# A change to a kernel

A Trainium2 kernel in raw Bass. Each change is traced through the code before it is run; then its result is given, and at the end why.

## The inputs

From the reference program:

~~~python
kernel_name = 'mk_conv_preact_d1_conv_nchw256_3b7cc1'
_drawn_inputs = setup_inputs
def setup_inputs(seed: int = 0):
    np.random.seed(seed)
    _w = jnp.asarray
    def _rec_inputs():
        import jax
        import jax.numpy as jnp
        _gk = jax.random.key(seed)
        x = -0.0003957 + 1 * jax.random.normal(jax.random.fold_in(_gk, 1), (16, 256, 56, 56), jnp.float32)
        return x
    x = _rec_inputs()
    def _L0_conv_setup():
        import jax, jax.numpy as jnp
        import numpy as np
        from jax import lax
        EPS = 0.0001
        K, STRIDE, PAD = (3, 1, 1)
        def _conv_nchw(x, w, stride, pad):
            return lax.conv_general_dilated(x, w, window_strides=(stride, stride), padding=[(pad, pad), (pad, pad)], dimension_numbers=('NCHW', 'OIHW', 'NCHW'))
        key = jax.random.key(seed)
        ks = jax.random.split(key, 6)
        N, C, H, W = (16, 256, 56, 56)
        Cout = 256
        return {'x': jax.random.normal(ks[0], (N, C, H, W), jnp.float32), 'bn_gamma': jax.random.uniform(ks[1], (C,), jnp.float32, 0.5, 1.5), 'bn_beta': jax.random.normal(ks[2], (C,), jnp.float32) * 0.1, 'conv_w': jax.random.normal(ks[3], (Cout, C, K, K), jnp.float32) * (1.0 / np.sqrt(C * K * K)), 'conv_b': jax.random.normal(ks[4], (Cout,), jnp.float32) * 0.01, 'beta_conv_b': jax.random.normal(ks[5], (1,), jnp.float32) * 0.01}
    _L0_conv_all = _L0_conv_setup()
    _L0_conv_in = {k: v for k, v in _L0_conv_all.items() if k in ('bn_gamma', 'bn_beta', 'conv_w', 'conv_b', 'beta_conv_b', )}
    del _L0_conv_all
    return {
        "x": x,
        "L0_conv_bn_gamma": _L0_conv_in["bn_gamma"],
        "L0_conv_bn_beta": _L0_conv_in["bn_beta"],
        "L0_conv_conv_w": _L0_conv_in["conv_w"],
        "L0_conv_conv_b": _L0_conv_in["conv_b"],
        "L0_conv_beta_conv_b": _L0_conv_in["beta_conv_b"],
    }
def setup_inputs(seed=0):
    import zlib
    import numpy as np
    out = dict(_drawn_inputs(seed))
    spreads = {}
    factors = {'L0_conv_conv_b': 8.0}
    for name, (base, spread) in spreads.items():
        noise = np.random.default_rng([zlib.crc32(name.encode()), seed]).standard_normal(out[name].shape)
        drawn = base * np.exp(spread * noise) if base else spread * noise
        out[name] = jnp.asarray(drawn.astype(out[name].dtype))
    for name, factor in factors.items():
        out[name] = (out[name] * factor).astype(out[name].dtype)
    return out
~~~

## The kernel

This version passes the check below. Parts that the changes do not touch are left out, as marked.

~~~python
from contextlib import ExitStack
import concourse.bass as bass
from concourse import mybir
F32 = mybir.dt.float32
F16 = mybir.dt.float16
U32 = mybir.dt.uint32
ALU = mybir.AluOpType
ACT = mybir.ActivationFunctionType
AX = mybir.AxisListType
P = 128
NI, C, H, W = 16, 256, 56, 56
CT = C // P
HR = H // 2
HPX = HR * W
J = W // 4
N = HR * J
K6 = 6
G4 = 2 * CT
UP = 60
GROUP = 8
GN_EPS, BN_EPS = 1e-5, 1e-4
SROWS = 7
SN = SROWS * W
SCH = HPX // SN
VPLANE = {0: 0, 5: 1, 1: 2, 2: 3, 3: 4, 4: 5}
BANKS = (1, 3, 2, 4, 0, 5)
C_GROUP, C_SEL, C_TRI, C_COUNT = 0, P, P + 15, P + 15 + P
C_WIDTH = C_COUNT + W
def conv_preact(nc, x, w_t, gamma, beta, conv_b, beta_b, consts, map_rows, out):
    x_v = x.rearrange("n (c p) (h r) w -> n c h p (r w)", p=P, h=2)
    out_v = out.rearrange("n (c p) (h r) w -> n c h p (r w)", p=P, h=2)
    x_pairs = x_v[1:NI - 1].rearrange("(i k) c h p f -> i k c h p f", k=2)
    w_v = w_t.rearrange("(c p) t o -> p c (t o)", p=P)
    with ExitStack() as ctx:
        def sb(name, shape, dt=F32):
            return ctx.enter_context(nc.sbuf_tensor(name, shape, dt))
        def sem(name):
            return ctx.enter_context(nc.semaphore(name))
        xb = sb("xb", [P, 2, G4, HPX])
        U = sb("U", [P, CT, 2, K6, 3, C], F16)
        V = sb("V", [P, 2, CT, K6, (H + 2) * J], F16)
        u = sb("u", [P, HR, UP], F16)
        T = sb("T", [P, K6, N], F16)
        T4 = sb("T4", [P, 4, N], F16)
        cq = sb("cq", [P, 4, N], F16)
        aq = sb("aq", [P, 2, N], F16)
        r = sb("r", [P, CT, HPX])
        ssum = sb("ssum", [P, HPX])
        shi = sb("shi", [P, HPX], F16)
# ... lines 50 to 64 left out
        mxb = sb("mxb", [P, C])
        scl = sb("scl", [P, C])
        inv_s = sb("inv_s", [P, CT])
        neg_inv = sb("neg_inv", [P, CT])
        st = sb("st", [P, 2, CT, 8, 6])
# ... lines 70 to 74 left out
        AB = sb("AB", [P, NI, 2, CT])
        eps = sb("eps", [P, 2])
        ab = sb("ab", [P, 2, 2, CT])
        scratch = V[:, :, :, :, :].rearrange("p a c k n -> p (a c k n)").bitcast(F32)
        wt = scratch[:, 0:CT * 9 * C].rearrange("p (c a b o) -> p c a b o", c=CT, a=3, b=3)
        wtmp = scratch[:, CT * 9 * C:CT * 9 * C + 6 * 3 * C].rearrange("p (k a o) -> p k a o", k=6, a=3)
        acc = ctx.enter_context(nc.psum_tensor("acc", [P, K6, 512], F32))
        csum = ctx.enter_context(nc.psum_tensor("csum", [P, 512], F32))
        box = ctx.enter_context(nc.psum_tensor("box", [P, 512], F32))
        w_in, vec_in, cst_in = sem("w_in"), sem("vec_in"), sem("cst_in")
        x_in = [[sem(f"x_in{a}{g}") for g in range(G4)] for a in range(2)]
        x_out = [[sem(f"x_out{a}{g}") for g in range(G4)] for a in range(2)]
        stats_read, aggr_done, mv_done = sem("stats_read"), sem("aggr_done"), sem("mv_done")
        wmax, wall, wrow, wscale = sem("wmax"), sem("wall"), sem("wrow"), sem("wscale")
        w_pool, w_act, scale_ready = sem("w_pool"), sem("w_act"), sem("scale_ready")
        step, dev_ready, grp = sem("step"), sem("dev_ready"), sem("grp")
        var_ready, root_out, coef_ready = (
            sem(s) for s in ("var_ready", "root_out", "coef_ready"))
        pads, weights_ready = sem("pads"), sem("weights_ready")
        ab_ready, u_ready, t_ready, t4_ready, cq_done, aq_done, v_ready = (
            sem(s) for s in ("ab_ready", "u_ready", "t_ready", "t4_ready", "cq_done", "aq_done", "v_ready"))
        hi_ready, lo_ready = sem("hi_ready"), sem("lo_ready")
        abs_done, q_ready, s_ready, cs_done, cs8_ready, crow_in = (
            sem(s) for s in ("abs_done", "q_ready", "s_ready", "cs_done", "cs8_ready", "crow_in"))
        hpart, hsum_ready, box_done, bm_ready, bm_stored = (
            sem(s) for s in ("hpart", "hsum_ready", "box_done", "bm_ready", "bm_stored"))
        bmap_in = [sem(f"bmap_in{h}") for h in range(2)]
        m13_done, m24_done, m05_done, ev13, sd_done, y05_done, y_done, scaled, added = (
            sem(s) for s in ("m13_done", "m24_done", "m05_done", "ev13", "sd_done", "y05_done",
                             "y_done", "scaled", "added"))
        WA = 12
        WP = 15
        STAT_LOADS = 16 * (NI // 2)
        def arrived(n, parity):
            return STAT_LOADS + 8 * (n - parity)
        def at_least(eng, s, value):
            if not (isinstance(value, int) and value <= 0):
                eng.wait_ge(s, value)
        def columns_of_u(first, step, count):
            return u[:, :, first:first + 4 * J].rearrange(
                "p r (j q) -> p q r j", q=4)[:, 0:(count - 1) * step + 1:step]
        def planes(t):
            return t.rearrange("p q (r j) -> p q r j", j=J)
        block = ctx.enter_context(nc.Block())
        @block.sync
        def _(sp):
            def stat_loads(i, even):
                for o, a in enumerate((1, 0)):
                    for g in range(G4):
                        if not isinstance(i, int):
                            sp.wait_ge(stats_read, 8 * i - 8 + G4 * o + g + 1)
                        sp.dma_start(xb[:, a, g, :], x_v[even + a, g % 2, g // 2])\
                          .then_inc(x_in[a][g], 16)
            stat_loads(0, NI - 2)
            with sp.Fori(1, NI // 2) as i:
                stat_loads(i, i * -2 + (NI - 2))
            def crow_load(m):
                sp.wait_ge(cs8_ready, m + 1)
                at_least(sp, hsum_ready, m)
                for k in range(2 * SCH):
                    sp.dma_start(crow[SROWS * k:SROWS * (k + 1), 1:W + 1],
                                 cs8[k:k + 1, :].rearrange("a (r w) -> a r w", w=W)).then_inc(crow_in, 16)
            def store(n, a, g):
                sp.wait_ge(added, 4 * n + g + 1)
                sp.dma_start(out_v[n, g % 2, g // 2], xb[:, a, g, :]).then_inc(x_out[a][g], 16)
            def load(n, a, g, pair, ahead):
                src = x_v[n] if pair is None else x_pairs[pair + ahead // 2, ahead % 2]
                sp.wait_ge(x_out[a][g], 8 * (n - a))
                sp.dma_start(xb[:, a, g, :], src[g % 2, g // 2]).then_inc(x_in[a][g], 16)
            def image(n, a, loads, last_loads, prep, first=False, pair=None):
                sp.wait_ge(bm_ready, n + 1)
                sp.dma_start(map_rows[n].rearrange("(h i r j) -> h r i j", h=2, i=4, r=HR)[0],
                             bm[0:HR]).then_inc(bm_stored, 16)
                sp.dma_start(map_rows[n].rearrange("(h i r j) -> h r i j", h=2, i=4, r=HR)[1],
                             bm[HR:H]).then_inc(bm_stored, 16)
                sp.wait_ge(bm_stored, 32 * n + 32)
                for h in range(2):
                    if not first:
                        sp.wait_ge(scaled, 4 * n - 2 + 2 * h)
                    sp.dma_start(bmap[:, h, :],
                                 map_rows[bass.ds(n, 1), h * HPX:(h + 1) * HPX].to_broadcast([P, HPX]))\
                      .then_inc(bmap_in[h], 16)
                if not first:
                    store(n - 1, 1 - a, 3)
                    if last_loads:
                        load(n + 1, 1 - a, 3, pair, 2 - a)
                for g in range(3):
                    if prep and g == 2:
                        crow_load(n + 1)
                    store(n, a, g)
                    if loads:
                        load(n + 2, a, g, pair, 3 - a)
# ... lines 167 to 179 left out
        def _(pool):
            done = [0]
            def after_own():
                pool.wait_ge(w_pool, done[0])
            def signal(ins):
                ins.then_inc(w_pool, 1)
                done[0] += 1
# ... lines 187 to 212 left out
            for a in range(2):
                for ci in range(CT):
                    for e in (0, (H + 1) * J):
                        last = nc.gpsimd.memset(V[:, a, ci, :, e:e + J], 0.0)
                        last.then_inc(weights_ready, 1)
            def add_x(n, a, g):
                pool.wait_ge(scaled, 4 * n + g + 1)
                xv = xb[:, a, g, :].rearrange("p (r j i) -> p r j i", j=J, i=4)
                yv = y[:, g % 2].rearrange("p i (r j) -> p r j i", j=J)
                nc.gpsimd.tensor_tensor(xv, xv, yv, ALU.add).then_inc(added, 1)
            def sum_rest(m, h):
                pool.wait_ge(hi_ready, 2 * m + h + 1)
                nc.gpsimd.tensor_tensor(slo[:, :], ssum[:, :], shi[:, :], ALU.subtract).then_inc(lo_ready, 1)
            def image(n, a, prep=True, first=False):
                if not first:
                    add_x(n - 1, 1 - a, 3)
                add_x(n, a, 0)
                if prep:
                    sum_rest(n + 1, 0)
                add_x(n, a, 1)
                if prep:
                    sum_rest(n + 1, 1)
                add_x(n, a, 2)
            for g in range(G4):
                pool.wait_ge(u_ready, g + 1)
                if g:
                    pool.wait_ge(cq_done, g)
                nc.gpsimd.tensor_scalar(planes(T4[:, :]), columns_of_u(0, 1, 4), 0.0, 8.0, ALU.max, ALU.mult)\
                  .then_inc(t4_ready, 1)
            sum_rest(0, 0)
            sum_rest(0, 1)
            image(0, 0, first=True)
# ... lines 245 to 248 left out
            add_x(NI - 1, 1, 3)
        @block.scalar
        def _(act):
            for c in range(CT):
                act.dma_start(wt[:, c], w_v[:, c].rearrange("p (a b o) -> p a b o", a=3, b=3)).then_inc(w_in, 16)
            act.dma_start(cst[:, :], consts).then_inc(cst_in, 16)
            for k, v in enumerate((gamma, beta, conv_b)):
                act.dma_start(vec[:, k, :], v).then_inc(vec_in, 16)
            act.dma_start(bb[:, :], beta_b.to_broadcast([P, 1])).then_inc(vec_in, 16)
            for ci in range(CT):
                w0, w1, w2 = (wt[:, ci, :, d, :] for d in range(3))
# ... lines 260 to 280 left out
            def coefficients(m, a):
                src = AB[:, m:m + 1] if isinstance(m, int) else AB[:, bass.ds(m, 1)]
                nc.scalar.activation(ab[:, a:a + 1], src, ACT.Copy).then_inc(ab_ready, 1)
                act.wait_ge(ab_ready, m + 1)
            def signs(m, a, g, with_t4=True):
                s = 4 * m + g
                c = g % 2
                act.wait_ge(x_in[a][g], arrived(m, a))
                at_least(act, t_ready, 2 * s)
                at_least(act, t4_ready, s)
                nc.scalar.activation(u[:, :, 1:W + 1], xb[:, a, g, :].rearrange("p (r w) -> p r w", w=W),
                                     ACT.Sign, scale=ab[:, a, 0, c:c + 1], bias=ab[:, a, 1, c:c + 1])\
                  .then_inc(u_ready, 1)
                at_least(act, cq_done, s)
                at_least(act, aq_done, s)
                act.wait_ge(u_ready, s + 1)
                nc.scalar.activation(planes(T[:, 0:4]), columns_of_u(2, 1, 4), ACT.Relu, scale=2.0)\
                  .then_inc(t_ready, 1)
                if with_t4:
                    nc.scalar.activation(planes(T4[:, :]), columns_of_u(0, 1, 4), ACT.Relu, scale=8.0)\
                      .then_inc(t4_ready, 1)
                nc.scalar.activation(planes(T[:, 4:6]), columns_of_u(1, 2, 2), ACT.Relu, scale=4.0)\
                  .then_inc(t_ready, 1)
            def absolute(m, a, g):
                c, h = g % 2, g // 2
                act.wait_ge(x_in[a][g], arrived(m, a))
                at_least(act, s_ready, 2 * m + h)
                nc.scalar.activation(r[:, c, :], xb[:, a, g, :], ACT.Abs, scale=ab[:, a, 0, c:c + 1],
                                     bias=ab[:, a, 1, c:c + 1]).then_inc(abs_done, 1)
                if c == 1:
                    act.wait_ge(abs_done, 4 * m + g + 1)
                    nc.scalar.activation(r[:, c, :], r[:, c, :], ACT.Relu, scale=-1.0, bias=1.0)\
                      .then_inc(q_ready, 1)
            def sum_high(m, h):
                act.wait_ge(s_ready, 2 * m + h + 1)
                at_least(act, cs_done, 2 * m + h)
                nc.scalar.activation(shi[:, :], ssum[:, :], ACT.Copy).then_inc(hi_ready, 1)
            def channel_sums(m):
                act.wait_ge(cs_done, 2 * m + 2)
                at_least(act, crow_in, 128 * m)
                nc.scalar.activation(cs8[:, :], csum[0:2 * SCH, 0:SN], ACT.Copy, bias=float(P))\
                  .then_inc(cs8_ready, 1)
            def evacuate(n, g):
                act.wait_ge(m13_done, 4 * n + g + 1)
                at_least(act, sd_done, 2 * (4 * n + g))
                nc.scalar.activation(m13[:, :, :], acc[:, 0:2, 0:N], ACT.Copy,
                                     scale=inv_s[:, g % 2:g % 2 + 1]).then_inc(ev13, 1)
            act.wait_ge(coef_ready, 1)
            act.wait_ge(pads, 5)
            coefficients(0, 0)
            for g in range(G4):
                signs(0, 0, g, with_t4=False)
            for g in range(3):
                absolute(0, 0, g)
            sum_high(0, 0)
            absolute(0, 0, 3)
            def image(n, a, prep=True, first=False):
                if first:
                    act.wait_ge(scale_ready, 2)
                    evacuate(0, 0)
                    sum_high(0, 1)
                if prep:
                    coefficients(n + 1, 1 - a)
                for g in range(G4):
                    if prep and g == 3:
                        sum_high(n + 1, 1)
                    if prep:
                        signs(n + 1, 1 - a, g)
                    if first and g == 0:
                        channel_sums(0)
                    else:
                        evacuate(n, g)
                    if prep and g == 1:
                        sum_high(n + 1, 0)
                    if prep:
                        for k in ((0, 1), (2,), (3,), ())[g]:
                            absolute(n + 1, 1 - a, k)
                        if g == 3:
                            channel_sums(n + 1)
            image(0, 0, first=True)
            with act.Fori(0, (NI - 2) // 2) as i:
# ... lines 362 to 365 left out
        def _(pe):
# ... lines 367 to 381 left out
            def sums(m, h):
                pe.wait_ge(hi_ready, 2 * m + h + 1)
                pe.wait_ge(lo_ready, 2 * m + h + 1)
                if h == 0:
                    at_least(pe, cs8_ready, m)
                    if isinstance(m, int) and m == 0:
                        pe.wait_ge(coef_ready, 1)
                for k in range(SCH):
                    j = SCH * h + k
                    for part in (shi, slo):
                        last = nc.tensor.matmul(
                            csum[0:2 * SCH, 0:SN], sel[:, 7 - j:15 - j], part[:, k * SN:(k + 1) * SN],
                            start=(j == 0 and part is shi), stop=(j == 2 * SCH - 1 and part is slo))
                last.then_inc(cs_done, 1)
            def boxed(n):
                pe.wait_ge(hsum_ready, n + 1)
                at_least(pe, bm_ready, n)
                nc.tensor.matmul(box[:, 0:W], cst[0:H, C_TRI:C_TRI + P], hsum[:, 1, :],
                                 start=True, stop=True).then_inc(box_done, 1)
            def products(n, a, g, pair):
                h, co = g // 2, g % 2
                free, count = ((ev13, 1), (sd_done, 2), (y05_done, 1))[pair]
                at_least(pe, free, count * (4 * n + g))
                for b in (2 * pair, 2 * pair + 1):
                    k = BANKS[b]
                    for ci in range(CT):
                        for dy in range(3):
                            at = (HR * h + dy) * J
                            for part in range(2):
                                last = nc.tensor.matmul(
                                    acc[:, b, 0:N], U[:, ci, part, k, dy, co * P:(co + 1) * P],
                                    V[:, a, ci, VPLANE[k], at:at + N],
                                    start=(ci + dy + part == 0), stop=(ci == CT - 1 and dy == 2 and part == 1))
                last.then_inc((m13_done, m24_done, m05_done)[pair], 1)
            def image(n, a, prep=True, first=False):
                pe.wait_ge(v_ready, 4 * n + 4)
                for g in range(G4):
                    products(n, a, g, 0)
                    if first and g == 0:
                        sums(0, 0)
                    elif g == (1 if first else 0):
                        boxed(n)
                    if prep and g == 2:
                        sums(n + 1, 0)
                    products(n, a, g, 1)
                    if prep and g == 3:
                        sums(n + 1, 1)
                    if first and g == 0:
                        sums(0, 1)
                    products(n, a, g, 2)
            pe.wait_ge(weights_ready, 2 * 2 * CT)
            pe.wait_ge(root_out, 1)
            pe.wait_ge(var_ready, 1)
            image(0, 0, first=True)
            with pe.Fori(0, (NI - 2) // 2) as i:
# ... lines 437 to 440 left out
        def _(dve):
            steps = [0]
            def chain(ins):
                steps[0] += 1
                ins.then_inc(step, 1)
                dve.wait_ge(step, steps[0])
            nc.vector.memset(one[:, :], 1.0).then_inc(pads, 1)
            nc.vector.memset(u[:, :, :], 0.5).then_inc(pads, 1)
            nc.vector.memset(crow[:, :], 0.0).then_inc(pads, 1)
            nc.vector.memset(eps[:, 0:1], GN_EPS)
            nc.vector.memset(eps[:, 1:2], BN_EPS).then_inc(pads, 1)
            def statistics(i):
                for o, a in enumerate((1, 0)):
                    for g in range(G4):
                        c, h = g % 2, g // 2
                        dve.wait_ge(x_in[a][g], 16 * i + 16)
                        for k in range(4):
                            last = nc.vector.bn_stats(st[:, a, c, 4 * h + k], xb[:, a, g, k * N:(k + 1) * N])
                        last.then_inc(stats_read, 1)
                    for c in range(CT):
                        dve.wait_ge(stats_read, 8 * i + G4 * o + 3 + c)
                        nc.vector.memset(mark[:, a, c:c + 1], 0.0)
                        nc.vector.bn_aggr(mvt[:, a, c, :], st[:, a, c]).then_inc(aggr_done, 1)
                dve.wait_ge(aggr_done, 4 * i + 4)
                nc.vector.tensor_copy(mv[:, bass.ds(NI - 2 - 2 * i, 2)], mvt[:, :]).then_inc(mv_done, 1)
            statistics(0)
            dve.wait_ge(w_in, 16 * CT)
            for c in range(CT):
                chain(nc.vector.tensor_reduce((scl, mxb)[c][:, :], wt[:, c].rearrange("p a b o -> p o (a b)"),
                                              AX.X, ALU.max, apply_absolute_value=True))
            nc.vector.tensor_tensor(scl[:, :], scl[:, :], mxb[:, :], ALU.max).then_inc(wmax, 1)
            statistics(1)
            dve.wait_ge(wall, 1)
            chain(nc.vector.tensor_scalar(mxb[:, :], mxb[:, :], 1e-30, None, ALU.max))
            chain(nc.vector.tensor_scalar(mxb[:, :].bitcast(U32), mxb[:, :].bitcast(U32), 0x7F800000, None,
# ... lines 476 to 486 left out
            chain(nc.vector.tensor_scalar(rcount[:, :], cst[0:H, C_COUNT:C_COUNT + W], float(C), bb[0:H, :],
                                          ALU.mult, ALU.add))
            chain(nc.vector.reciprocal(rcount[:, :], rcount[:, :]))
            with dve.Fori(2, NI // 2) as i:
                statistics(i)
            mean = mv[:, :, :, 0].rearrange("p n c -> p (n c)")
            var = mv[:, :, :, 1].rearrange("p n c -> p (n c)")
# ... lines 494 to 532 left out
            chain(nc.vector.tensor_tensor(of_ab(1), of_ab(0), by_c(mg), ALU.mult))
            nc.vector.tensor_tensor(of_ab(1), all_n(off), of_ab(1), ALU.subtract).then_inc(coef_ready, 1)
            def transform(m, a, g):
                c, h = g % 2, g // 2
                s = 4 * m + g
                at = (1 + HR * h) * J
                vk = lambda k, n=1: V[:, a, c, VPLANE[k]:VPLANE[k] + n, at:at + N]
                if not (isinstance(m, int) and m == 0):
                    dve.wait_ge(m05_done, 4 * m - 4)
                at_least(dve, v_ready, s)
                dve.wait_ge(t_ready, 2 * s + 1)
                dve.wait_ge(t4_ready, s + 1)
                nc.vector.tensor_tensor(cq[:, :, :], T[:, 0:4], T4[:, :], ALU.subtract).then_inc(cq_done, 1)
                dve.wait_ge(t_ready, 2 * s + 2)
                nc.vector.tensor_tensor(aq[:, :, :], T[:, 2:6:3], T[:, 0:5:4], ALU.subtract).then_inc(aq_done, 1)
                dve.wait_ge(cq_done, s + 1)
                nc.vector.tensor_tensor(vk(0, 2), cq[:, 2:4], cq[:, 0:2], ALU.subtract)
                nc.vector.scalar_tensor_tensor(out=vk(1), in0=cq[:, 2:3], scalar=6.0, in1=cq[:, 1:2],
                                               op0=ALU.add, op1=ALU.add)
                nc.vector.tensor_tensor(vk(2), cq[:, 2:3], cq[:, 1:2], ALU.subtract)
                dve.wait_ge(aq_done, s + 1)
                nc.vector.tensor_tensor(vk(3), aq[:, 0:1], aq[:, 1:2], ALU.add)
                nc.vector.tensor_tensor(vk(4), aq[:, 0:1], aq[:, 1:2], ALU.subtract).then_inc(v_ready, 1)
            def pair_sum(m, h):
                dve.wait_ge(abs_done, 4 * m + 2 * h + 1)
                dve.wait_ge(q_ready, 2 * m + h + 1)
                at_least(dve, lo_ready, 2 * m + h)
                nc.vector.scalar_tensor_tensor(out=ssum[:, :], in0=r[:, 0, :], scalar=1.0, in1=r[:, 1, :],
                                               op0=ALU.min, op1=ALU.subtract).then_inc(s_ready, 1)
            def columns(n):
                dve.wait_ge(crow_in, 128 * n + 128)
                nc.vector.tensor_tensor(hsum[:, 0, :], crow[:, 0:W], crow[:, 1:W + 1], ALU.add)\
                  .then_inc(hpart, 1)
                dve.wait_ge(hpart, n + 1)
                at_least(dve, box_done, n)
                nc.vector.tensor_tensor(hsum[:, 1, :], hsum[:, 0, :], crow[:, 2:W + 2], ALU.add)\
                  .then_inc(hsum_ready, 1)
            def beta_map(n):
                dve.wait_ge(box_done, n + 1)
                at_least(dve, bm_stored, 32 * n)
                nc.vector.scalar_tensor_tensor(
                    out=bm[:, :, :].rearrange("p i j -> p j i"),
                    in0=box[0:H, 0:W].rearrange("p (j i) -> p j i", i=4), scalar=bb[0:H, :],
                    in1=rcount[:, :].rearrange("p (j i) -> p j i", i=4), op0=ALU.add, op1=ALU.mult)\
                  .then_inc(bm_ready, 1)
            def sums_and_differences(n, g):
                co = g % 2
                dve.wait_ge(m24_done, 4 * n + g + 1)
                dve.wait_ge(ev13, 4 * n + g + 1)
                for k, scale in ((0, inv_s), (2, neg_inv)):
                    nc.vector.scalar_tensor_tensor(
                        out=sd[:, k:k + 2], in0=acc[:, 2:4, 0:N], scalar=scale[:, co:co + 1], in1=m13[:, :],
                        op0=ALU.mult, op1=ALU.add).then_inc(sd_done, 1)
            def finish(n, g):
                co, h = g % 2, g // 2
                s = 4 * n + g
                yb = y[:, g % 2]
                dve.wait_ge(m05_done, s + 1)
                dve.wait_ge(sd_done, 2 * s + 2)
# ... lines 592 to 601 left out
                nc.vector.tensor_tensor(yb[:, 0], yb[:, 0], sd[:, 1], ALU.add)
                nc.vector.scalar_tensor_tensor(out=yb[:, 3], in0=sd[:, 3], scalar=8.0, in1=yb[:, 3],
                                               op0=ALU.mult, op1=ALU.add).then_inc(y_done, 1)
                dve.wait_ge(y_done, s + 1)
                dve.wait_ge(bmap_in[h], 16 * n + 16)
                flat = yb.rearrange("p i n -> p (i n)")
                nc.vector.scalar_tensor_tensor(out=flat, in0=flat, scalar=vec[:, 2, co:co + 1], in1=bmap[:, h, :],
                                               op0=ALU.add, op1=ALU.mult).then_inc(scaled, 1)
            dve.wait_ge(weights_ready, 2 * 2 * CT)
            for g in range(G4):
                transform(0, 0, g)
            for h in range(2):
                pair_sum(0, h)
            def image(n, a, prep=True, first=False):
                if first:
                    transform(1, 1, 0)
                    sums_and_differences(0, 0)
                    columns(0)
                    beta_map(0)
                for g in range(G4):
                    if not first and g == 0:
                        columns(n)
                    if prep and g == 1:
                        pair_sum(n + 1, 0)
                    if g > 0:
                        finish(n, g - 1)
                    elif not first:
                        finish(n - 1, 3)
                        beta_map(n)
                    if not (first and g == 0):
                        if prep:
                            transform(n + 1, 1 - a, g)
                        sums_and_differences(n, g)
                    if prep and g == 2:
                        pair_sum(n + 1, 1)
            image(0, 0, first=True)
# ... lines 638 to 642 left out
def kernel(x, L0_conv_bn_gamma, L0_conv_bn_beta, L0_conv_conv_w, L0_conv_conv_b, L0_conv_beta_conv_b):
# ... lines 644 to 646 left out
    def column(v):
        return np.ascontiguousarray(np.asarray(v).reshape(CT, P).T)
# ... lines 649 to 653 left out
    rows = np.arange(H)
# ... lines 655 to 668 left out
    args = {name: nc.dram_tensor(name, v.shape, F32, kind="ExternalInput").ap() for name, v in arrays.items()}
    map_rows = nc.dram_tensor("map_rows", (NI, H * W), F32, kind="Internal").ap()
    out = nc.dram_tensor("out", (NI, C, H, W), F32, kind="ExternalOutput").ap()
# ... lines 672 to 676 left out
~~~

## The check

Each version is built for the chip and then run in the instruction-level simulator with its race detector on. The run must end, and the outputs must be finite and agree with the reference within bounds. A version can fail by a data race, a semaphore race, a deadlock, NaN or inf, wrong values, a read of memory that it has not written, or a refusal by the build. The simulator fills memory that was never written with NaN and refuses most reads of bytes that still belong to an earlier tile.

## Change 1, to the kernel above

~~~diff
--- before.py
+++ after.py
@@ -14,6 +14,7 @@
 HPX = HR * W
 J = W // 4
 N = HR * J
+NX = N + J
 K6 = 6
 G4 = 2 * CT
 UP = 60
@@ -36,14 +37,14 @@
             return ctx.enter_context(nc.sbuf_tensor(name, shape, dt))
         def sem(name):
             return ctx.enter_context(nc.semaphore(name))
-        xb = sb("xb", [P, 2, G4, HPX])
+        xb = sb("xb", [P, 2, CT, 2, HPX])
         U = sb("U", [P, CT, 2, K6, 3, C], F16)
         V = sb("V", [P, 2, CT, K6, (H + 2) * J], F16)
-        u = sb("u", [P, HR, UP], F16)
-        T = sb("T", [P, K6, N], F16)
-        T4 = sb("T4", [P, 4, N], F16)
-        cq = sb("cq", [P, 4, N], F16)
-        aq = sb("aq", [P, 2, N], F16)
+        u = sb("u", [P, HR + 1, UP], F16)
+        T = sb("T", [P, K6, NX], F16)
+        T4 = sb("T4", [P, 4, NX], F16)
+        cq = sb("cq", [P, 4, NX], F16)
+        aq = sb("aq", [P, 2, NX], F16)
         r = sb("r", [P, CT, HPX])
         ssum = sb("ssum", [P, HPX])
         shi = sb("shi", [P, HPX], F16)
@@ -81,7 +82,8 @@
         acc = ctx.enter_context(nc.psum_tensor("acc", [P, K6, 512], F32))
         csum = ctx.enter_context(nc.psum_tensor("csum", [P, 512], F32))
         box = ctx.enter_context(nc.psum_tensor("box", [P, 512], F32))
-        w_in, vec_in, cst_in = sem("w_in"), sem("vec_in"), sem("cst_in")
+        w_in = [sem(f"w_in{c}") for c in range(CT)]
+        vec_in, cst_in = sem("vec_in"), sem("cst_in")
         x_in = [[sem(f"x_in{a}{g}") for g in range(G4)] for a in range(2)]
         x_out = [[sem(f"x_out{a}{g}") for g in range(G4)] for a in range(2)]
         stats_read, aggr_done, mv_done = sem("stats_read"), sem("aggr_done"), sem("mv_done")
@@ -91,11 +93,11 @@
         var_ready, root_out, coef_ready = (
             sem(s) for s in ("var_ready", "root_out", "coef_ready"))
         pads, weights_ready = sem("pads"), sem("weights_ready")
-        ab_ready, u_ready, t_ready, t4_ready, cq_done, aq_done, v_ready = (
-            sem(s) for s in ("ab_ready", "u_ready", "t_ready", "t4_ready", "cq_done", "aq_done", "v_ready"))
+        ab_ready, u_ready, t_ready, cq_done, aq_done, v_ready = (
+            sem(s) for s in ("ab_ready", "u_ready", "t_ready", "cq_done", "aq_done", "v_ready"))
         hi_ready, lo_ready = sem("hi_ready"), sem("lo_ready")
-        abs_done, q_ready, s_ready, cs_done, cs8_ready, crow_in = (
-            sem(s) for s in ("abs_done", "q_ready", "s_ready", "cs_done", "cs8_ready", "crow_in"))
+        clip, abs_done, q_ready, s_ready, cs_done, cs8_ready, crow_in = (
+            sem(s) for s in ("clip", "abs_done", "q_ready", "s_ready", "cs_done", "cs8_ready", "crow_in"))
         hpart, hsum_ready, box_done, bm_ready, bm_stored = (
             sem(s) for s in ("hpart", "hsum_ready", "box_done", "bm_ready", "bm_stored"))
         bmap_in = [sem(f"bmap_in{h}") for h in range(2)]
@@ -110,11 +112,11 @@
         def at_least(eng, s, value):
             if not (isinstance(value, int) and value <= 0):
                 eng.wait_ge(s, value)
-        def columns_of_u(first, step, count):
-            return u[:, :, first:first + 4 * J].rearrange(
-                "p r (j q) -> p q r j", q=4)[:, 0:(count - 1) * step + 1:step]
-        def planes(t):
-            return t.rearrange("p q (r j) -> p q r j", j=J)
+        def chunk(a, g):
+            return xb[:, a, g % 2, g // 2, :]
+        def rows_of(m, g):
+            halo = isinstance(m, int) and m == 0
+            return (HR * (g // 2) + halo * (g // 2), HR + (-halo if g // 2 else halo))
         block = ctx.enter_context(nc.Block())
         @block.sync
         def _(sp):
@@ -123,8 +125,10 @@
                     for g in range(G4):
                         if not isinstance(i, int):
                             sp.wait_ge(stats_read, 8 * i - 8 + G4 * o + g + 1)
-                        sp.dma_start(xb[:, a, g, :], x_v[even + a, g % 2, g // 2])\
+                        sp.dma_start(chunk(a, g), x_v[even + a, g % 2, g // 2])\
                           .then_inc(x_in[a][g], 16)
+            for c in range(CT):
+                sp.dma_start(wt[:, c], w_v[:, c].rearrange("p (a b o) -> p a b o", a=3, b=3)).then_inc(w_in[c], 16)
             stat_loads(0, NI - 2)
             with sp.Fori(1, NI // 2) as i:
                 stat_loads(i, i * -2 + (NI - 2))
@@ -136,11 +140,11 @@
                                  cs8[k:k + 1, :].rearrange("a (r w) -> a r w", w=W)).then_inc(crow_in, 16)
             def store(n, a, g):
                 sp.wait_ge(added, 4 * n + g + 1)
-                sp.dma_start(out_v[n, g % 2, g // 2], xb[:, a, g, :]).then_inc(x_out[a][g], 16)
+                sp.dma_start(out_v[n, g % 2, g // 2], chunk(a, g)).then_inc(x_out[a][g], 16)
             def load(n, a, g, pair, ahead):
                 src = x_v[n] if pair is None else x_pairs[pair + ahead // 2, ahead % 2]
                 sp.wait_ge(x_out[a][g], 8 * (n - a))
-                sp.dma_start(xb[:, a, g, :], src[g % 2, g // 2]).then_inc(x_in[a][g], 16)
+                sp.dma_start(chunk(a, g), src[g % 2, g // 2]).then_inc(x_in[a][g], 16)
             def image(n, a, loads, last_loads, prep, first=False, pair=None):
                 sp.wait_ge(bm_ready, n + 1)
                 sp.dma_start(map_rows[n].rearrange("(h i r j) -> h r i j", h=2, i=4, r=HR)[0],
@@ -217,7 +221,7 @@
                         last.then_inc(weights_ready, 1)
             def add_x(n, a, g):
                 pool.wait_ge(scaled, 4 * n + g + 1)
-                xv = xb[:, a, g, :].rearrange("p (r j i) -> p r j i", j=J, i=4)
+                xv = chunk(a, g).rearrange("p (r j i) -> p r j i", j=J, i=4)
                 yv = y[:, g % 2].rearrange("p i (r j) -> p r j i", j=J)
                 nc.gpsimd.tensor_tensor(xv, xv, yv, ALU.add).then_inc(added, 1)
             def sum_rest(m, h):
@@ -233,12 +237,6 @@
                 if prep:
                     sum_rest(n + 1, 1)
                 add_x(n, a, 2)
-            for g in range(G4):
-                pool.wait_ge(u_ready, g + 1)
-                if g:
-                    pool.wait_ge(cq_done, g)
-                nc.gpsimd.tensor_scalar(planes(T4[:, :]), columns_of_u(0, 1, 4), 0.0, 8.0, ALU.max, ALU.mult)\
-                  .then_inc(t4_ready, 1)
             sum_rest(0, 0)
             sum_rest(0, 1)
             image(0, 0, first=True)
@@ -249,8 +247,6 @@
             add_x(NI - 1, 1, 3)
         @block.scalar
         def _(act):
-            for c in range(CT):
-                act.dma_start(wt[:, c], w_v[:, c].rearrange("p (a b o) -> p a b o", a=3, b=3)).then_inc(w_in, 16)
             act.dma_start(cst[:, :], consts).then_inc(cst_in, 16)
             for k, v in enumerate((gamma, beta, conv_b)):
                 act.dma_start(vec[:, k, :], v).then_inc(vec_in, 16)
@@ -282,33 +278,35 @@
                 src = AB[:, m:m + 1] if isinstance(m, int) else AB[:, bass.ds(m, 1)]
                 nc.scalar.activation(ab[:, a:a + 1], src, ACT.Copy).then_inc(ab_ready, 1)
                 act.wait_ge(ab_ready, m + 1)
-            def signs(m, a, g, with_t4=True):
+            def signs(m, a, g):
                 s = 4 * m + g
-                c = g % 2
+                c, h = g % 2, g // 2
+                row, rows = rows_of(m, g)
                 act.wait_ge(x_in[a][g], arrived(m, a))
-                at_least(act, t_ready, 2 * s)
-                at_least(act, t4_ready, s)
-                nc.scalar.activation(u[:, :, 1:W + 1], xb[:, a, g, :].rearrange("p (r w) -> p r w", w=W),
-                                     ACT.Sign, scale=ab[:, a, 0, c:c + 1], bias=ab[:, a, 1, c:c + 1])\
-                  .then_inc(u_ready, 1)
+                if rows > HR:
+                    act.wait_ge(x_in[a][g + 2], arrived(m, a))
+                at_least(act, t_ready, 3 * s)
+                nc.scalar.activation(
+                    u[:, 0:rows, 1:W + 1],
+                    xb[:, a, c, :, :].rearrange("p h (r w) -> p (h r) w", w=W)[:, row:row + rows],
+                    ACT.Sign, scale=ab[:, a, 0, c:c + 1], bias=ab[:, a, 1, c:c + 1]).then_inc(u_ready, 1)
                 at_least(act, cq_done, s)
                 at_least(act, aq_done, s)
                 act.wait_ge(u_ready, s + 1)
-                nc.scalar.activation(planes(T[:, 0:4]), columns_of_u(2, 1, 4), ACT.Relu, scale=2.0)\
-                  .then_inc(t_ready, 1)
-                if with_t4:
-                    nc.scalar.activation(planes(T4[:, :]), columns_of_u(0, 1, 4), ACT.Relu, scale=8.0)\
-                      .then_inc(t4_ready, 1)
-                nc.scalar.activation(planes(T[:, 4:6]), columns_of_u(1, 2, 2), ACT.Relu, scale=4.0)\
-                  .then_inc(t_ready, 1)
+                col = lambda first, step, count: u[:, 0:rows, first:first + 4 * J].rearrange(
+                    "p r (j q) -> p q r j", q=4)[:, 0:(count - 1) * step + 1:step]
+                view = lambda t: t[:, :, 0:rows * J].rearrange("p q (r j) -> p q r j", j=J)
+                nc.scalar.activation(view(T[:, 0:4]), col(2, 1, 4), ACT.Relu, scale=2.0).then_inc(t_ready, 1)
+                nc.scalar.activation(view(T4[:, :]), col(0, 1, 4), ACT.Relu, scale=8.0).then_inc(t_ready, 1)
+                nc.scalar.activation(view(T[:, 4:6]), col(1, 2, 2), ACT.Relu, scale=4.0).then_inc(t_ready, 1)
             def absolute(m, a, g):
                 c, h = g % 2, g // 2
                 act.wait_ge(x_in[a][g], arrived(m, a))
                 at_least(act, s_ready, 2 * m + h)
-                nc.scalar.activation(r[:, c, :], xb[:, a, g, :], ACT.Abs, scale=ab[:, a, 0, c:c + 1],
+                nc.scalar.activation(r[:, c, :], chunk(a, g), ACT.Abs, scale=ab[:, a, 0, c:c + 1],
                                      bias=ab[:, a, 1, c:c + 1]).then_inc(abs_done, 1)
                 if c == 1:
-                    act.wait_ge(abs_done, 4 * m + g + 1)
+                    act.wait_ge(abs_done, 4 * (m - 1) + g + 1)
                     nc.scalar.activation(r[:, c, :], r[:, c, :], ACT.Relu, scale=-1.0, bias=1.0)\
                       .then_inc(q_ready, 1)
             def sum_high(m, h):
@@ -328,15 +326,14 @@
             act.wait_ge(coef_ready, 1)
             act.wait_ge(pads, 5)
             coefficients(0, 0)
-            for g in range(G4):
-                signs(0, 0, g, with_t4=False)
-            for g in range(3):
-                absolute(0, 0, g)
+            signs(0, 0, 0)
+            signs(0, 0, 1)
             sum_high(0, 0)
-            absolute(0, 0, 3)
+            signs(0, 0, 2)
+            signs(0, 0, 3)
+            act.wait_ge(scale_ready, 2)
             def image(n, a, prep=True, first=False):
                 if first:
-                    act.wait_ge(scale_ready, 2)
                     evacuate(0, 0)
                     sum_high(0, 1)
                 if prep:
@@ -346,15 +343,15 @@
                         sum_high(n + 1, 1)
                     if prep:
                         signs(n + 1, 1 - a, g)
-                    if first and g == 0:
-                        channel_sums(0)
-                    else:
+                    if not (first and g == 0):
                         evacuate(n, g)
                     if prep and g == 1:
                         sum_high(n + 1, 0)
                     if prep:
                         for k in ((0, 1), (2,), (3,), ())[g]:
                             absolute(n + 1, 1 - a, k)
+                            if first and g == k == 0:
+                                channel_sums(0)
                         if g == 3:
                             channel_sums(n + 1)
             image(0, 0, first=True)
@@ -414,21 +411,26 @@
                                     start=(ci + dy + part == 0), stop=(ci == CT - 1 and dy == 2 and part == 1))
                 last.then_inc((m13_done, m24_done, m05_done)[pair], 1)
             def image(n, a, prep=True, first=False):
-                pe.wait_ge(v_ready, 4 * n + 4)
+                if not first:
+                    pe.wait_ge(v_ready, 4 * n + 4)
                 for g in range(G4):
+                    if first and g % 2 == 0:
+                        pe.wait_ge(v_ready, g + 2)
                     products(n, a, g, 0)
-                    if first and g == 0:
-                        sums(0, 0)
-                    elif g == (1 if first else 0):
+                    if first and g == 1:
+                        sums(0, 1)
+                    if not first and g == 0:
                         boxed(n)
                     if prep and g == 2:
                         sums(n + 1, 0)
                     products(n, a, g, 1)
+                    if first and g == 1:
+                        boxed(0)
                     if prep and g == 3:
                         sums(n + 1, 1)
+                    products(n, a, g, 2)
                     if first and g == 0:
-                        sums(0, 1)
-                    products(n, a, g, 2)
+                        sums(0, 0)
             pe.wait_ge(weights_ready, 2 * 2 * CT)
             pe.wait_ge(root_out, 1)
             pe.wait_ge(var_ready, 1)
@@ -449,13 +451,18 @@
             nc.vector.memset(crow[:, :], 0.0).then_inc(pads, 1)
             nc.vector.memset(eps[:, 0:1], GN_EPS)
             nc.vector.memset(eps[:, 1:2], BN_EPS).then_inc(pads, 1)
+            for c in range(CT):
+                dve.wait_ge(w_in[c], 16)
+                chain(nc.vector.tensor_reduce((scl, mxb)[c][:, :], wt[:, c].rearrange("p a b o -> p o (a b)"),
+                                              AX.X, ALU.max, apply_absolute_value=True))
+            nc.vector.tensor_tensor(scl[:, :], scl[:, :], mxb[:, :], ALU.max).then_inc(wmax, 1)
             def statistics(i):
                 for o, a in enumerate((1, 0)):
                     for g in range(G4):
                         c, h = g % 2, g // 2
                         dve.wait_ge(x_in[a][g], 16 * i + 16)
                         for k in range(4):
-                            last = nc.vector.bn_stats(st[:, a, c, 4 * h + k], xb[:, a, g, k * N:(k + 1) * N])
+                            last = nc.vector.bn_stats(st[:, a, c, 4 * h + k], chunk(a, g)[:, k * N:(k + 1) * N])
                         last.then_inc(stats_read, 1)
                     for c in range(CT):
                         dve.wait_ge(stats_read, 8 * i + G4 * o + 3 + c)
@@ -464,12 +471,6 @@
                 dve.wait_ge(aggr_done, 4 * i + 4)
                 nc.vector.tensor_copy(mv[:, bass.ds(NI - 2 - 2 * i, 2)], mvt[:, :]).then_inc(mv_done, 1)
             statistics(0)
-            dve.wait_ge(w_in, 16 * CT)
-            for c in range(CT):
-                chain(nc.vector.tensor_reduce((scl, mxb)[c][:, :], wt[:, c].rearrange("p a b o -> p o (a b)"),
-                                              AX.X, ALU.max, apply_absolute_value=True))
-            nc.vector.tensor_tensor(scl[:, :], scl[:, :], mxb[:, :], ALU.max).then_inc(wmax, 1)
-            statistics(1)
             dve.wait_ge(wall, 1)
             chain(nc.vector.tensor_scalar(mxb[:, :], mxb[:, :], 1e-30, None, ALU.max))
             chain(nc.vector.tensor_scalar(mxb[:, :].bitcast(U32), mxb[:, :].bitcast(U32), 0x7F800000, None,
@@ -487,7 +488,7 @@
             chain(nc.vector.tensor_scalar(rcount[:, :], cst[0:H, C_COUNT:C_COUNT + W], float(C), bb[0:H, :],
                                           ALU.mult, ALU.add))
             chain(nc.vector.reciprocal(rcount[:, :], rcount[:, :]))
-            with dve.Fori(2, NI // 2) as i:
+            with dve.Fori(1, NI // 2) as i:
                 statistics(i)
             mean = mv[:, :, :, 0].rearrange("p n c -> p (n c)")
             var = mv[:, :, :, 1].rearrange("p n c -> p (n c)")
@@ -533,29 +534,48 @@
             chain(nc.vector.tensor_tensor(of_ab(1), of_ab(0), by_c(mg), ALU.mult))
             nc.vector.tensor_tensor(of_ab(1), all_n(off), of_ab(1), ALU.subtract).then_inc(coef_ready, 1)
             def transform(m, a, g):
-                c, h = g % 2, g // 2
-                s = 4 * m + g
-                at = (1 + HR * h) * J
-                vk = lambda k, n=1: V[:, a, c, VPLANE[k]:VPLANE[k] + n, at:at + N]
+                c, s = g % 2, 4 * m + g
+                row, rows = rows_of(m, g)
+                at, n = (1 + row) * J, rows * J
+                vk = lambda k, count=1: V[:, a, c, VPLANE[k]:VPLANE[k] + count, at:at + n]
                 if not (isinstance(m, int) and m == 0):
                     dve.wait_ge(m05_done, 4 * m - 4)
                 at_least(dve, v_ready, s)
-                dve.wait_ge(t_ready, 2 * s + 1)
-                dve.wait_ge(t4_ready, s + 1)
-                nc.vector.tensor_tensor(cq[:, :, :], T[:, 0:4], T4[:, :], ALU.subtract).then_inc(cq_done, 1)
-                dve.wait_ge(t_ready, 2 * s + 2)
-                nc.vector.tensor_tensor(aq[:, :, :], T[:, 2:6:3], T[:, 0:5:4], ALU.subtract).then_inc(aq_done, 1)
+                dve.wait_ge(t_ready, 3 * s + 2)
+                nc.vector.tensor_tensor(cq[:, :, 0:n], T[:, 0:4, 0:n], T4[:, :, 0:n], ALU.subtract)\
+                  .then_inc(cq_done, 1)
+                dve.wait_ge(t_ready, 3 * s + 3)
+                nc.vector.tensor_tensor(aq[:, :, 0:n], T[:, 2:6:3, 0:n], T[:, 0:5:4, 0:n], ALU.subtract)\
+                  .then_inc(aq_done, 1)
                 dve.wait_ge(cq_done, s + 1)
-                nc.vector.tensor_tensor(vk(0, 2), cq[:, 2:4], cq[:, 0:2], ALU.subtract)
-                nc.vector.scalar_tensor_tensor(out=vk(1), in0=cq[:, 2:3], scalar=6.0, in1=cq[:, 1:2],
+                nc.vector.tensor_tensor(vk(0, 2), cq[:, 2:4, 0:n], cq[:, 0:2, 0:n], ALU.subtract)
+                nc.vector.scalar_tensor_tensor(out=vk(1), in0=cq[:, 2:3, 0:n], scalar=6.0, in1=cq[:, 1:2, 0:n],
                                                op0=ALU.add, op1=ALU.add)
-                nc.vector.tensor_tensor(vk(2), cq[:, 2:3], cq[:, 1:2], ALU.subtract)
+                nc.vector.tensor_tensor(vk(2), cq[:, 2:3, 0:n], cq[:, 1:2, 0:n], ALU.subtract)
                 dve.wait_ge(aq_done, s + 1)
-                nc.vector.tensor_tensor(vk(3), aq[:, 0:1], aq[:, 1:2], ALU.add)
-                nc.vector.tensor_tensor(vk(4), aq[:, 0:1], aq[:, 1:2], ALU.subtract).then_inc(v_ready, 1)
+                nc.vector.tensor_tensor(vk(3), aq[:, 0:1, 0:n], aq[:, 1:2, 0:n], ALU.add)
+                nc.vector.tensor_tensor(vk(4), aq[:, 0:1, 0:n], aq[:, 1:2, 0:n], ALU.subtract)\
+                  .then_inc(v_ready, 1)
+            def clipped(h):
+                for c in range(CT):
+                    dve.wait_ge(x_in[0][2 * h + c], arrived(0, 0))
+                    nc.vector.tensor_scalar(r[:, c, :], chunk(0, 2 * h + c), AB[:, 0, 0, c:c + 1],
+                                            AB[:, 0, 1, c:c + 1], ALU.mult, ALU.add).then_inc(clip, 1)
+                for c in range(CT):
+                    dve.wait_ge(clip, 5 * h + c + 1)
+                    nc.vector.tensor_scalar(r[:, c, :].bitcast(U32), r[:, c, :].bitcast(U32), 0x7FFFFFFF, None,
+                                            ALU.bitwise_and).then_inc(clip, 1)
+                dve.wait_ge(clip, 5 * h + 4)
+                nc.vector.tensor_scalar(r[:, 1, :], r[:, 1, :], 1.0, 1.0, ALU.min, ALU.subtract)\
+                  .then_inc(clip, 1)
+            def clipped_sum(h):
+                dve.wait_ge(clip, 5 * h + 5)
+                at_least(dve, lo_ready, h)
+                nc.vector.scalar_tensor_tensor(out=ssum[:, :], in0=r[:, 0, :], scalar=1.0, in1=r[:, 1, :],
+                                               op0=ALU.min, op1=ALU.add).then_inc(s_ready, 1)
             def pair_sum(m, h):
-                dve.wait_ge(abs_done, 4 * m + 2 * h + 1)
-                dve.wait_ge(q_ready, 2 * m + h + 1)
+                dve.wait_ge(abs_done, 4 * (m - 1) + 2 * h + 1)
+                dve.wait_ge(q_ready, 2 * (m - 1) + h + 1)
                 at_least(dve, lo_ready, 2 * m + h)
                 nc.vector.scalar_tensor_tensor(out=ssum[:, :], in0=r[:, 0, :], scalar=1.0, in1=r[:, 1, :],
                                                op0=ALU.min, op1=ALU.subtract).then_inc(s_ready, 1)
@@ -583,9 +603,8 @@
                     nc.vector.scalar_tensor_tensor(
                         out=sd[:, k:k + 2], in0=acc[:, 2:4, 0:N], scalar=scale[:, co:co + 1], in1=m13[:, :],
                         op0=ALU.mult, op1=ALU.add).then_inc(sd_done, 1)
-            def finish(n, g):
-                co, h = g % 2, g // 2
-                s = 4 * n + g
+            def outputs(n, g):
+                co, s = g % 2, 4 * n + g
                 yb = y[:, g % 2]
                 dve.wait_ge(m05_done, s + 1)
                 dve.wait_ge(sd_done, 2 * s + 2)
@@ -602,36 +621,48 @@
                 nc.vector.tensor_tensor(yb[:, 0], yb[:, 0], sd[:, 1], ALU.add)
                 nc.vector.scalar_tensor_tensor(out=yb[:, 3], in0=sd[:, 3], scalar=8.0, in1=yb[:, 3],
                                                op0=ALU.mult, op1=ALU.add).then_inc(y_done, 1)
-                dve.wait_ge(y_done, s + 1)
+            def scale_outputs(n, g):
+                co, h = g % 2, g // 2
+                yb = y[:, g % 2]
+                dve.wait_ge(y_done, 4 * n + g + 1)
                 dve.wait_ge(bmap_in[h], 16 * n + 16)
                 flat = yb.rearrange("p i n -> p (i n)")
                 nc.vector.scalar_tensor_tensor(out=flat, in0=flat, scalar=vec[:, 2, co:co + 1], in1=bmap[:, h, :],
                                                op0=ALU.add, op1=ALU.mult).then_inc(scaled, 1)
             dve.wait_ge(weights_ready, 2 * 2 * CT)
-            for g in range(G4):
-                transform(0, 0, g)
+            dve.wait_ge(coef_ready, 1)
             for h in range(2):
-                pair_sum(0, h)
+                clipped(h)
+                transform(0, 0, 2 * h)
+                clipped_sum(h)
+                transform(0, 0, 2 * h + 1)
+            def finish(n, g):
+                outputs(n, g)
+                scale_outputs(n, g)
             def image(n, a, prep=True, first=False):
                 if first:
+                    sums_and_differences(0, 0)
+                    outputs(0, 0)
                     transform(1, 1, 0)
-                    sums_and_differences(0, 0)
                     columns(0)
                     beta_map(0)
-                for g in range(G4):
-                    if not first and g == 0:
+                    sums_and_differences(0, 1)
+                    pair_sum(1, 0)
+                    transform(1, 1, 1)
+                    scale_outputs(0, 0)
+                for g in range(2 if first else 0, G4):
+                    if g == 0:
                         columns(n)
                     if prep and g == 1:
                         pair_sum(n + 1, 0)
                     if g > 0:
                         finish(n, g - 1)
-                    elif not first:
+                    else:
                         finish(n - 1, 3)
                         beta_map(n)
-                    if not (first and g == 0):
-                        if prep:
-                            transform(n + 1, 1 - a, g)
-                        sums_and_differences(n, g)
+                    if prep:
+                        transform(n + 1, 1 - a, g)
+                    sums_and_differences(n, g)
                     if prep and g == 2:
                         pair_sum(n + 1, 1)
             image(0, 0, first=True)
~~~

### Trace

1. The diff, in order.
- `NX = N + J` = 406. `xb` becomes [P, 2, CT, 2, HPX]. `u` gains a row; `T`, `T4`, `cq`, `aq` widen to NX.
- `w_in` becomes a list of two semaphores. `t4_ready` goes and `clip` is new.
- `chunk` and `rows_of` replace `columns_of_u` and `planes`.
- Sync: the `wt` loads come here from ACT, ahead of the statistics loads.
- Pool: the T4 block is removed, and `add_x` uses `chunk`.
- ACT: `signs` has a halo for image 0 and three `t_ready` increments. `absolute` counts from image 1. The prologue is reordered, and `channel_sums(0)` moves behind `absolute(1, 1, 0)`.
- PE: image 0 waits for `v_ready` in halves; `sums` and `boxed` move.
- DVE: the weight maxima come before `statistics(0)`, and the loop starts at 1. `transform` uses row ranges. `clipped` and `clipped_sum` are new. `finish` is split, and image 0 is reordered.

2. Layout of `xb`. `chunk(a, g)` is `xb[:, a, g % 2, g // 2, :]`, used by loads, stores, bn_stats, `absolute` and `add_x` alike. In `signs`, "p h (r w) -> p (h r) w" merges h (stride 1568) with r (stride 56, count 28). 28*56 = 1568, so the merge is contiguous. Every operand keeps its partitions in dim 0.

3. Does the halo cover V exactly? For m = 0, `rows_of` gives (0, 29) for g = 0, 1 and (29, 27) for g = 2, 3. V rows written are 1..29 and 30..56. Rows 0 and 57 are the Pool memsets. PE for h = 0 reads rows 0..29 (dy = 2 starts at row 2 and takes 28), after `v_ready` >= 2, so every row exists. DVE then writes rows 30..56 beside those reads, with no shared bytes. For h = 1 PE reads rows 28..57 after `v_ready` >= 4. For m = 1, or a loop value, `halo` is False and the ranges are (0, 28) and (28, 28).

4. Has the extra input row arrived? `if rows > HR: act.wait_ge(x_in[a][g + 2], arrived(m, a))` waits for 128 on the other half. `u[:, 0:29]` lies within the memset `u`, so the pad columns 0 and 57 hold 0.5. The maximum width 29*14 = 406 fits NX. All consumers slice `0:n` with n = rows*14, so no unwritten tail of `T` or `cq` is read.

5. `t_ready` counts. `signs(s)` increments in the order T[0:4], T4, T[4:6]. DVE waits for 3s+2 before `cq`, which reads the first two, and for 3s+3 before `aq`. At s = 0 these are 2 and 3, at s = 4 they are 14 and 15, and at s = 63 they are 191 and 192. The next `u` write waits for 3s, hence for all three readers. `T` and `T4` are overwritten after `cq_done` and `aq_done` reach s. T4 now has one writer, ACT, so removing Pool's block drops no needed wait.

6. Weights. Each reduce waits for `w_in[c]` at 16 and is chained; the max follows both. `wt` lies in V scratch, unused until `weights_ready` 8. ACT's and Pool's weight bodies are partly left out, but `wmax` and what follows now come only after both loads. Sync's loop waits on `stats_read`, while DVE finishes `statistics(0)` before waiting on `wall`. That wait depends on the earlier `wmax`, so no cycle forms. The loop covers i = 1..7, so all eight pairs are counted.

7. `clipped`. Are the scalars written? `AB[:, 0, 0/1, c:c+1]` comes from the DVE chain; the last write increments `coef_ready`, and `dve.wait_ge(coef_ready, 1)` precedes the read. For h = 0 the affines bring `clip` to 1 and 2; the ANDs wait for 1 and 2 and bring 3 and 4; the min/subtract waits for 4 and gives 5; `clipped_sum` waits for 5. For h = 1 the values are 6..10. Each same-engine read-after-write therefore has its semaphore, as the Trainium skill's Vector engine page demands. The affines of h = 1 overwrite `r` after `clipped_sum(0)`. `transform(0, 0, 1)` between them waits for its own `cq_done` 2, an increment issued later on the same queue.

8. Values of `clipped`. |z| comes from masking the sign bit; r1 = min(|z1|, 1) - 1, and the sum is min(|z0|, 1) + r1. Before it was min(|z0|, 1) - relu(1 - |z1|), the same number. Is 0x7FFFFFFF safe as an immediate? It is not an exact fp32 value, unlike 0x7F800000 in the passing line. The Trainium skill's page on scalar operands and raw-bit mode states that an immediate in bit-vector mode is a raw 32-bit pattern, so the mask arrives whole if it is encoded from the integer. A small doubt remains over that encoding.

9. `ssum`, `shi`, `slo`. `clipped_sum(1)` waits for `lo_ready` 1, which follows ACT's and Pool's reads. `sum_high(0, 1)` waits for `cs_done` 1, which PE gives after `lo_ready` 1. Pool's second `slo` write follows `hi_ready` 2, hence `cs_done` 1. `absolute(1, 1, 0)` writes `r` after `s_ready` 2, so both clipped sums have read it.

10. Shifted counts. `absolute` starts at m = 1: `abs_done` is 1, 2, 3, 4 for it, and the wait at g = 1 is for 2. `pair_sum(1, 0)` asks for `abs_done` 1 and `q_ready` 1; `pair_sum(1, 1)` asks for 3 and 2. At m = 15 the last waits are 59 and 30, reached within 60 and 30 increments.

11. Deadlock in the prologue? DVE runs clipped(0), transform 0, sum 0, transform 1. ACT runs signs 0, signs 1 (`cq_done` 1), `sum_high(0, 0)` with `s_ready` 1, signs 2, signs 3. Pool supplies `lo_ready` 1 for `clipped_sum(1)`. PE computes g = 0 with zero-count waits, then `sums(0, 0)`. ACT evacuates g = 0 after `scale_ready` 2 and does `sum_high(0, 1)`.

12. Deadlock in image 0? PE g = 1: pair 0 needs `ev13` 1; `sums(0, 1)` needs hi and lo at 2, already coming; pair 1 needs `sd_done` 2. ACT's `channel_sums(0)` gets `cs_done` 2, Sync's row loads follow, and DVE `columns(0)` gets 128. `boxed(0)` then lets `beta_map(0)` run. Pair 2 needs `y05_done` 1, from `outputs(0, 0)` (partly left out) issued earlier. `sums_and_differences(0, 1)` needs `m24_done` 2 (before `boxed`) and `ev13` 2, which ACT gives after `signs(1, 1, 1)`; that needs `cq_done` 5, from `transform(1, 1, 0)` ahead of it. `pair_sum(1, 0)` precedes ACT's wait for `s_ready` 3. `scale_outputs(0, 0)` then gives `scaled` 1, Pool does `add_x` and `sum_rest(1, 0)`, and PE's `sums(1, 0)` at g = 2 proceeds. No cycle appears.

13. Buffers in the new order. `sd` is overwritten for g = 1 after `outputs(0, 0)`, with `transform(1, 1, 0)` and its waits on later own increments between. `scale_outputs(0, 0)` waits for `y_done` 1 and `bmap_in[0]` 16. `y[:, 0]` is next written in `finish(0, 2)`, whose guard on Pool sits in the left-out part. `csum` and `box` stay in their own banks, and the `acc` waits are unchanged.

14. Space grows by 120 + 168 + 112 + 112 + 56 = 568 bytes; the total cannot be formed from the printed lines.

15. Forecast: no fault was found in order, coverage or counts. The riskiest new access is PE's read of V row 29 before the second half is transformed; it is closed by `rows_of` giving 29 rows together with `pe.wait_ge(v_ready, g + 2)`. Residual risks are the sign mask's encoding (wrong values) and the unseen lines. The version should pass.

Verdict before the run: it passes the check (chance of passing: 84 in 100).

### Result

The version passed the check.

## Why change 1 passed

A near version failed with a semaphore race:

~~~text
SemaphoreRace: DVE (I-2454) waits for semaphore $100 w_in >= 16, which can be met by SP (I-52) (incremented it to 16) and also by SP (I-53) (incremented it to 32): on hardware the wait may pass after either.
~~~

From that version to this one:

~~~diff
--- before.py
+++ after.py
@@ -83,5 +83,6 @@
         csum = ctx.enter_context(nc.psum_tensor("csum", [P, 512], F32))
         box = ctx.enter_context(nc.psum_tensor("box", [P, 512], F32))
-        w_in, vec_in, cst_in = sem("w_in"), sem("vec_in"), sem("cst_in")
+        w_in = [sem(f"w_in{c}") for c in range(CT)]
+        vec_in, cst_in = sem("vec_in"), sem("cst_in")
         x_in = [[sem(f"x_in{a}{g}") for g in range(G4)] for a in range(2)]
         x_out = [[sem(f"x_out{a}{g}") for g in range(G4)] for a in range(2)]
@@ -128,5 +129,5 @@
                           .then_inc(x_in[a][g], 16)
             for c in range(CT):
-                sp.dma_start(wt[:, c], w_v[:, c].rearrange("p (a b o) -> p a b o", a=3, b=3)).then_inc(w_in, 16)
+                sp.dma_start(wt[:, c], w_v[:, c].rearrange("p (a b o) -> p a b o", a=3, b=3)).then_inc(w_in[c], 16)
             stat_loads(0, NI - 2)
             with sp.Fori(1, NI // 2) as i:
@@ -452,5 +453,5 @@
             nc.vector.memset(eps[:, 1:2], BN_EPS).then_inc(pads, 1)
             for c in range(CT):
-                dve.wait_ge(w_in, 16 * (c + 1))
+                dve.wait_ge(w_in[c], 16)
                 chain(nc.vector.tensor_reduce((scl, mxb)[c][:, :], wt[:, c].rearrange("p a b o -> p o (a b)"),
                                               AX.X, ALU.max, apply_absolute_value=True))
@@ -630,4 +631,5 @@
                                                op0=ALU.add, op1=ALU.mult).then_inc(scaled, 1)
             dve.wait_ge(weights_ready, 2 * 2 * CT)
+            dve.wait_ge(coef_ready, 1)
             for h in range(2):
                 clipped(h)
~~~

The change moves each weight maximum to start as soon as its own half of `wt` has landed. The kernel before it waited once with `dve.wait_ge(w_in, 16 * CT)`, that is 32. With two loads of 16 each, 32 needs every increment, so one shared semaphore was sound.

Splitting the wait is where it could most easily break. The near version kept one `w_in` and waited for `16 * (c + 1)`. Its message says the wait for 16 can be met by SP (I-52) or SP (I-53): the two loads are issued back to back from sync, and nothing orders their completions. The deciding rule comes from the message and from the Trainium skill's page on DMA. That page says up to 16 engines finish independently, completion is not FIFO per issuing engine, and two DMAs in flight on one semaphore can fill each other's count. The reduce of `wt[:, 0]` could then read bytes that have not landed.

Here `w_in = [sem(f"w_in{c}") for c in range(CT)]`, `.then_inc(w_in[c], 16)` and `dve.wait_ge(w_in[c], 16)` give each load its own semaphore. Its full 16 can come from that load alone. The repair also adds `dve.wait_ge(coef_ready, 1)` before `clipped`, which plays no part in the race that the message reports.

On a chip. No chip run of this version is shown, and a pass in the simulator leaves that open.

The trace in hindsight. The forecast rested on the absence of a fault in order and counts. Step 6 quotes the deciding wait, "Each reduce waits for `w_in[c]` at 16", but never asks why two semaphores are needed once the single wait for 32 is split, so the central risk is passed over rather than closed. Step 15 names V row 29 as the riskiest access instead. The pass settles, in the simulator, step 8's doubt over the 0x7FFFFFFF immediate. Step 6 leaned on partly left-out weight bodies, step 12 on the partly left-out `outputs`, and step 13 on a left-out guard for `y`; the pass shows no fault there in the simulator.

To carry over. When one wait for the total of several DMA loads is split into a wait per load, check that each load has its own semaphore or is issued only once the loads before it on a shared one are known to have landed, because a partial count on one shared by loads in flight together does not say which load has landed.
